# A change to a kernel

A Trainium2 kernel in raw Bass. Each change is traced through the code before it is run; then its result is given, and at the end why.

## The inputs

The reference program's inputs, by name, type and shape:

~~~text
x: float32 [2, 512, 1024]
ctx_4096: float32 [2, 1024, 1024]
L0_attn_Wqkv: float32 [1024, 768]
L0_attn_bqkv: float32 [768]
L0_attn_Wo: float32 [256, 1024]
L0_attn_bo: float32 [1024]
L0_xattn_x1_scale: float32 [1]
L0_xattn_x1_zp: float32 [1]
L0_xattn_x2_scale: float32 [1]
L0_xattn_x2_zp: float32 [1]
L0_ffn_c1_w: float32 [16, 1024]
L0_ffn_c2_w: float32 [3584, 16]
L0_ffn_w1: float32 [3584, 1024]
L0_ffn_w2t: float32 [3584, 1024]
~~~

## The kernel

This version passes the check below. Parts that the changes do not touch are left out, as marked.

~~~python
from contextlib import ExitStack
import concourse.bass as bass
from concourse import mybir
P = 128
F32 = mybir.dt.float32
F32R = mybir.dt.float32r
BF16 = mybir.dt.bfloat16
ALU = mybir.AluOpType
ACT = mybir.ActivationFunctionType
AX = mybir.AxisListType
KB = 1024
BANK = 512
# ... lines 13 to 20 left out
def job_order():
    both = lambda kind, a: [(kind, a, 0), (kind, a, 1)]
# ... lines 23 to 34 left out
    jobs += both("T3", 0) + both("T3", 1) + both("XA", 7)
    for t in range(2, 6):
        jobs += both("T3", t)
    jobs += [("U", 0)] + both("T3", 6) + both("T3", 7)
    return jobs
JOBS = job_order()
NJ = len(JOBS)
PLAIN = 1
FIRST_ORDER = [(0, 0), (1, 0), (0, 1), (1, 1)]
FAST_ORDER = [(0, 0), (1, 1), (0, 1), (1, 0)]
C_BANK = {(0, 0): 4, (0, 1): 2, (1, 1): 1, (1, 0): 0}
FIRST_C_BANK = {(0, 0): 5, (1, 0): 0, (0, 1): 1, (1, 1): 2}
FIRST_BANKS = [3, 4, 5, 1, 2, 0, 3, 4, 5, 1, 2, 0, 3, 4, 5, 1]
# ... lines 48 to 54 stand in the diff
VAR_ORDER = [(1, t) for t in range(7)] + [(2, 0), (1, 7)] + [(2, t) for t in range(1, 8)]
HI_KINDS = ("T1", "Q", "V", "PT", "O", "T3")
def nth(*job):
    return JOBS.index(job)
def last_in(b):
    return max(n for n in range(NJ) if n % RING == b)
def nth_hi(*job):
    return sum(j[0] in HI_KINDS for j in JOBS[:nth(*job)])
def nth_chain(rnd, t):
    return next(n for n, (r, first, count) in enumerate(CHAINS) if r == rnd and first <= t < first + count)
def decoder_layer(nc, x_in, xT_in, ctx_in, wqkv, bqk, bv, wo, bo, s1, z1, s2, z2, c1, c2, w1, w2, out):
    D = x_in.shape[2]
    NT = x_in.shape[0]
# ... lines 68 to 72 left out
    RANK = c1.shape[2]
    SLOTS = P // RANK
    BLK = 64
    NG = c2.shape[0]
    GH = c2.shape[2]
    GJ = GH // P
    SB = TB * P
    PAIRS = NT // 2
    SCALE = 1.0 / 16.0
# ... lines 82 to 121 left out
    H = KD // 2
# ... lines 123 to 134 left out
    T_raw = {n: at(f"T{n}_raw", kb, [P, H, SB], F32) for n, kb in ((1, 104), (2, 128), (3, 120), (4, 128))}
    B11_raw = at("B11_raw", 120, [P, H, SB], F32)
# ... lines 137 to 142 left out
    c2_raw = at("c2_raw", 204, [P, GH], F32)
    c2_stack = at("c2_stack", 205, [P, GH], F32R)
# ... lines 145 to 167 left out
    inv1, inv2, s12, d1, d2, cs, rb_mul, rb_add = (qd[:, i:i + 1] for i in range(8))
# ... lines 169 to 173 left out
    q1_sum = small("q1_sum", [P, NT], F32)
    pinv = small("pinv", [P, NT], F32)
    rowbias = small("rowbias", [P, NT], F32)
# ... lines 177 to 180 left out
    with ExitStack() as ctx:
# ... lines 182 to 198 left out
        c2_loaded = sem("c2_loaded")
# ... lines 200 to 206 left out
        order_ready = sem("order_ready")
# ... lines 208 to 210 left out
        bank_free = sem("bank_free")
# ... lines 212 to 237 left out
        q1_done = sem("q1_done")
# ... lines 239 to 243 left out
        rowbias_ready = sem("rowbias_ready")
# ... lines 245 to 250 left out
        A_hi_done = sem("A_hi_done")
        A_lo_done = sem("A_lo_done")
# ... lines 253 to 256 left out
        late_lo_done = sem("late_lo_done")
        T_summing = sem("T_summing")
        T_hi_done = sem("T_hi_done")
        T_lo_done = sem("T_lo_done")
        mask_loaded = [sem(f"mask_loaded{n}") for n in range(PAIRS)]
        turning = sem("turning")
        masked = sem("masked")
        c2_done = sem("c2_done")
        c2_hi_done = sem("c2_hi_done")
        score_done = sem("score_done")
# ... lines 267 to 275 left out
        def job_bank(*job):
            return bank[nth(*job) % RING]
# ... lines 278 to 290 left out
        NU = 2 * NT
# ... lines 292 to 326 left out
        def _(sp):
# ... lines 328 to 358 left out
            def load_c2(g):
                for i in range(SLOTS):
                    sp.dma_start(c2_raw[RANK * i:RANK * (i + 1), :], c2[g]).then_inc(c2_loaded, 16)
# ... lines 362 to 368 left out
            def turn_q1(t):
                if t >= 4:
                    sp.wait_ge(mm_done, nth("XA", t - 4, 1) + 1)
                sp.wait_ge(q1_done, t + 1)
# ... lines 373 to 379 left out
            sp.wait_ge(c2_done, 1)
            load_c2(1)
            def turn_mask(g, n):
                sp.wait_ge(pick_ready, g * PAIRS + (n + 1))
                sp.sem_inc(turning, 1)
                half = slice(2 * (n % 2), 2 * (n % 2) + 2)
# ... lines 386 to 388 left out
            def next_group(g, last):
# ... lines 390 to 392 left out
                if not last:
                    sp.wait_ge(c2_done, g + 2)
# ... lines 395 to 398 left out
                sp.wait_ge(unit_done, g * NU + NU)
# ... lines 400 to 406 left out
            for p in range(1, NU - 2, 2):
                t = tile_order(NG - 1)[p // 2]
                sp.wait_ge(unit_added, (NG - 1) * NU + p + 1)
                sp.dma_start(out[t], x[:, t, :]).then_inc(stored, 16)
            t = tile_order(NG - 1)[NT - 1]
            for n, c in ((NU - 1, slice(0, BANK)), (NU + 1, slice(BANK + GH, D))):
                sp.wait_ge(unit_added, (NG - 1) * NU + n)
# ... lines 414 to 416 left out
        def _(pool):
# ... lines 418 to 421 left out
            for n, i in enumerate(W_ORDER):
                for h in range(2):
# ... lines 424 to 428 left out
                    nc.gpsimd.tensor_tensor(W_lo[:, i, k, :], W_raw[:, i, k, :], W_hi[:, i, k, :].bitcast(F32),
                                            ALU.subtract).then_inc(W_lo_done, 1)
            pool.wait_ge(bias_loaded, 48)
            def add_bo(*tiles):
                for t in tiles:
# ... lines 434 to 437 left out
                    nc.gpsimd.tensor_tensor(x[:, t, :], x[:, t, :], bo_b[:, :], ALU.add).then_inc(bo_added, 1)
            def lo_xT(p):
                for h in range(2):
                    pool.wait_ge(xT_hi_done, 2 * p + h + 1)
                    at_pair = token_pair(p, h)
                    nc.gpsimd.tensor_tensor(xT_lo[1][at_pair], xT_raw[at_pair], xT_hi[1][at_pair].bitcast(F32),
                                            ALU.subtract).then_inc(xT_lo_done, 1)
# ... lines 445 to 449 left out
            def add_q2(b, i):
# ... lines 451 to 458 left out
                add = q2_sum[b][:, :].bitcast(F32) if i > 1 else q2[b][:, 0, :]
                nc.gpsimd.tensor_tensor(q2_sum[b][:, :], add, q2[b][:, i, :],
                                        ALU.add).then_inc(q2_summed if i == KD - 1 else summing, 1)
            def cut_Wo():
                pool.wait_ge(Wo_hi_done, 1)
                nc.gpsimd.tensor_tensor(Wo_lo[:, :, :], Wo_raw[:, :, :], Wo_hi[:, :, :].bitcast(F32),
                                        ALU.subtract).then_inc(Wo_lo_done, 1)
            def convert_ctx(*tiles):
                for i in tiles:
# ... lines 468 to 470 left out
                    nc.gpsimd.tensor_scalar(q2[i // KD][:, i % KD, :], ctx_slot[i % 4], -(ROUND + CENTRE), 1.0,
                                            ALU.add, ALU.mult).then_inc(q2_done, 1)
# ... lines 473 to 490 left out
            nc.gpsimd.tensor_tensor(odd, c1_wide.to_broadcast([P, KD, SLOTS // 2, RANK]), odd.bitcast(F32),
                                    ALU.subtract).then_inc(c1_done, 1)
            for i in range(1, KD):
                add_q2(1, i)
            def add_corr(t):
                pool.wait_ge(normed, TB + t + 1)
                pool.wait_ge(bank_free, nth("CB", t // TB, 1) + 1)
                nc.gpsimd.tensor_tensor(x[:, t, :], x[:, t, :], corr[:, t // TB, :], ALU.add).then_inc(corr_added, 1)
            def norm3(t):
                pool.wait_ge(rstd_ready, nth_chain(2, t) + 1)
                if t >= 4:
                    pool.wait_ge(mm_done, nth("T3", t - 4, 1) + 1)
                nc.gpsimd.tensor_scalar(xn3[t % 4][:, :], x[:, t, :], rstd[:, t:t + 1], nmr[:, t:t + 1], ALU.mult,
                                        ALU.add).then_inc(normed3, 1)
            def lo_A(g, i, raw, hi, lo):
                pool.wait_ge(A_hi_done, cuts_before(g) + (i + 1))
                nc.gpsimd.tensor_tensor(lo[:, :, :], raw[:, :, :], hi[:, :, :].bitcast(F32), ALU.subtract).then_inc(A_lo_done, 1)
            def lo_w2(g, j):
                pool.wait_ge(w2_hi_done, g * GJ + (j + 1))
                nc.gpsimd.tensor_tensor(w2_lo[:, j, :], w2_raw[:, j, :], w2_hi[:, j, :].bitcast(F32), ALU.subtract).then_inc(w2_lo_done, 1)
            def plain_lo(g, i):
                lo_A(g, i, raws[i], (slot0, slot1, slot2, cut_tmp)[i], (lo_A11, lo_r12, lo_r21, lo_r22)[i])
            steps = [0]
            def T_step(dst, a, b, op, part):
                a, b = (v[:, :, part].bitcast(F32) for v in (a, b))
                nc.gpsimd.tensor_tensor(dst[:, :, part], a, b, op).then_inc(T_summing, 1)
                steps[0] += 1
                pool.wait_ge(T_summing, steps[0])
            def sum_T2(half):
                T_step(T_raw[2], B22[0], T_raw[1], ALU.subtract, tokens(half))
                T_step(T_raw[2], T_raw[2], B22[1], ALU.add, tokens(half))
            def sum_T3(half):
                T_step(T_raw[3], T_raw[2], B11_raw, ALU.subtract, tokens(half))
            def sum_T4(half):
                T_step(T_raw[4], B21[0], T_raw[2], ALU.subtract, tokens(half))
                T_step(T_raw[4], T_raw[4], B21[1], ALU.add, tokens(half))
            def lo_T(n, half):
                pool.wait_ge(T_hi_done, T_CUTS.index((n, half)) + 1)
                m = tokens(half)
                nc.gpsimd.tensor_tensor(T_lo[n][:, :, m], T_raw[n][:, :, m], T_hi[n][:, :, m].bitcast(F32),
                                        ALU.subtract).then_inc(T_lo_done, 1)
            plain_lo(0, 0)
            for t in range(NT):
                add_corr(t)
            nc.gpsimd.iota(order[:, :], pattern=[[-1, BLK]], base=BLK, channel_multiplier=0,
# ... lines 536 to 547 stand in the diff
            lo_T(1, 0)
            lo_T(2, 0)
            lo_w2(0, 0)
            lo_w2(0, 1)
            pool.wait_ge(bank_free, NJ)
            lo_T(1, 1)
# ... lines 554 to 559 stand in the diff
            lo_T(3, 1)
            lo_T(4, 0)
            lo_T(4, 1)
            def combine(g, n, dst, a, b, op):
                nc.gpsimd.tensor_tensor(dst[:, :, :], a[:, :, :], b[:, :, :], op).then_inc(comb_done, 1)
                pool.wait_ge(comb_done, fast(g, 4, n))
            def add_mask(g, dst, part, r, b):
                for n in range(2):
                    pool.wait_ge(mask_loaded[2 * b + n], (g - PLAIN) * 16 + 16)
                nc.gpsimd.tensor_tensor(by_tile(dst), by_tile(part), mask_of(r, b), ALU.add).then_inc(masked, 1)
            with pool.Fori(PLAIN, NG) as g:
                pool.wait_ge(r_loaded[2], g * 16 + 16)
                pool.wait_ge(r_loaded[3], g * 16 + 16)
                combine(g, 0, tmp, r21, r22, ALU.add)
                lo_A(g, 0, r11, slot0, lo_A11)
                lo_A(g, 1, tmp, slot1, lo_S1)
                combine(g, 1, tmp, tmp, r11, ALU.subtract)
                combine(g, 2, r21, r11, r21, ALU.subtract)
                pool.wait_ge(r_loaded[1], g * 16 + 16)
                combine(g, 3, r11, r12, tmp, ALU.subtract)
# ... lines 580 to 593 left out
        def _(act):
            def roots(rnd, t):
# ... lines 596 to 601 left out
                nc.scalar.activation(sdev[:, s], var[rnd][:, s] if on_act(rnd, t) else mv[:, s, 1], ACT.Sqrt, bias=eps,
                                     scale=4.0).then_inc(sdev_ready, 1)
            def variance(rnd, t):
# ... lines 605 to 608 left out
                nc.scalar.activation(spread[:, n % 2, :], x[:, t, :], ACT.Square, bias=mean32[rnd][:, t:t + 1],
                                     scale=1.0 / 32.0, accum_out=var[rnd][:, t:t + 1]).then_inc(var_done, 1)
            def norm(rnd, t):
# ... lines 612 to 616 left out
                if rnd == 1 and t >= 2:
                    act.wait_ge(q1_done, t - 1)
                dst = xn[:, t % 2, :]
                mul, add = (qmul, qadd) if rnd == 1 else (rstd, nmr)
                func = ACT.Relu if rnd == 1 else ACT.Identity
                nc.scalar.activation(dst, x[:, t, :], func, bias=add[:, t:t + 1],
                                     scale=mul[:, t:t + 1]).then_inc(normed, 1)
            def hi_T(rnd, t, h):
                job = ("T1" if rnd == 0 else "T3", t, h)
                act.wait_ge(mm_done, nth(*job) + 1)
                nc.scalar.activation(
                    xT_hi[t // TB][:, 4 * h:4 * h + 4, (t % TB) * P:(t % TB + 1) * P],
# ... lines 629 to 638 stand in the diff
                        act.wait_ge(xT_normed, p + 1)
                    else:
                        act.wait_ge(bank_free, nth("R", p) + 1)
                    at_pair = token_pair(p, h)
                    nc.scalar.activation(xT_hi[1][at_pair], xT_raw[at_pair], ACT.Copy).then_inc(xT_hi_done, 1)
            def hi_W(i, h):
                act.wait_ge(W_loaded[i][h], 16)
                k = slice(h * KD // 2, (h + 1) * KD // 2)
                nc.scalar.activation(W_hi[:, i, k, :], W_raw[:, i, k, :], ACT.Copy).then_inc(W_hi_done, 1)
            def hi_Q(b, c):
# ... lines 649 to 652 left out
                nc.scalar.activation(dst[:, c % DC, :], job_bank("Q", b, c)[:, :], ACT.Identity,
                                     bias=bqk_s[:, c:c + 1], scale=1.0).then_inc(hi_done, 1)
            def hi_V(b, i):
# ... lines 656 to 658 left out
                if (b, i) == (0, 0):
                    for s, pv in enumerate(value_halves(0, 0)):
                        last = nc.scalar.activation(v_hi[0][:, s, :], pv, ACT.Copy)
                    last.then_inc(hi_done, 1)
                    return
                nc.scalar.activation(v_hi[b][:, 2 * i:2 * i + 2, :],
                                     job_bank("V", b, i)[:, :].rearrange("p (t d) -> p t d", t=2),
                                     ACT.Copy).then_inc(hi_done, 1)
            def exp(b, i):
# ... lines 668 to 673 left out
                nc.scalar.activation(probs[:, i, :], job_bank("S", b, i)[:, :], ACT.Exp, bias=nbias[:, n:n + 1],
                                     scale=SCALE, accum_out=psum_row[:, n:n + 1]).then_inc(exp_done, 1)
            def hi_PT(b, i):
                act.wait_ge(mm_done, nth("PT", b, i) + 1)
                nc.scalar.activation(pT_hi[:, :, i * P:(i + 1) * P],
                                     job_bank("PT", b, i)[:, :].rearrange("p (k m) -> p k m", k=TB),
                                     ACT.Copy).then_inc(hi_done, 1)
            def hi_O(b, c):
                act.wait_ge(mm_done, nth("O", b, c) + 1)
                nc.scalar.activation(oT_hi[b][:, c, :], job_bank("O", b, c)[:, :], ACT.Copy).then_inc(hi_done, 1)
            def scale_ctx(i):
                act.wait_ge(ctx_loaded[i % 4], 16 * (i // 4 + 1))
                nc.scalar.activation(ctx_slot[i % 4], ctx_slot[i % 4], ACT.Relu, bias=qp[:, 3:4],
                                     scale=inv2).then_inc(ctx_scaled, 1)
            def centre_q1(t):
# ... lines 689 to 695 left out
                nc.scalar.activation(q1[:, t % 4, :], xn[:, t % 2, :], ACT.Identity, bias=uncentre, scale=1.0,
                                     accum_out=q1_sum[:, t:t + 1]).then_inc(q1_done, 1)
            def hi_A(g, i, src, slot):
                nc.scalar.activation(slot[:, :, :], src[:, :, :], ACT.Copy).then_inc(A_hi_done, 1)
            def plain_hi(g, i):
                if i == 0:
                    act.wait_ge(mm_done, nth("O", 1, 1) + 1)
                act.wait_ge(r_loaded[i], 16 * g + 16)
                hi_A(g, i, raws[i], (slot0, slot1, slot2, cut_tmp)[i])
            def hi_w2(g, j):
                act.wait_ge(w2_loaded[j], g * 16 + 16)
                if isinstance(g, int) and g == 0:
                    act.wait_ge(mm_done, nth("XA", NT - 1, 1) + 1)
                nc.scalar.activation(w2_hi[:, j, :], w2_raw[:, j, :], ACT.Copy).then_inc(w2_hi_done, 1)
            def hi_T_sum(n, half):
                if n == 1:
                    act.wait_ge(bank_free, nth("T3", 5 + 2 * half, 0) + 1)
                elif n == 2:
                    if half == 0:
                        act.wait_ge(T_summing, 2)
                    else:
                        act.wait_ge(bank_free, NJ)
                elif n == 3:
                    act.wait_ge(T_summing, 3 + half)
                    act.wait_ge(hid_done, 4 * PLAIN)
                else:
                    act.wait_ge(T_summing, 6 + 2 * half)
                    act.wait_ge(T_lo_done, T_CUTS.index((3, half)) + 1)
                m = tokens(half)
                nc.scalar.activation(T_hi[n][:, :, m], T_raw[n][:, :, m], ACT.Copy).then_inc(T_hi_done, 1)
            def copy_p1(g):
                act.wait_ge(prod_done, fast(g, PRODS, 0))
                nc.scalar.activation(p1, bank[0][:, :], ACT.Copy).then_inc(p1_copied, 1)
            def hi_u(b):
                if b == 0:
                    act.wait_ge(mm_done, nth("U", 0) + 1)
# ... lines 732 to 737 stand in the diff
                else:
                    act.wait_ge(sum_done, summed(g, f"c{r + 1}{b + 1}"))
                    if (r, b) == (1, 1):
                        act.wait_ge(masked, fast(g, MASKED, 1))
# ... lines 742 to 752 left out
            both(hi_T, 0, 0)
            hi_W(W_ORDER[0], 1)
            both(hi_T, 0, 1)
# ... lines 756 to 759 left out
            both(hi_T, 0, 2)
            hi_W(W_ORDER[1], 1)
            hi_V(0, 0)
            both(hi_T, 0, 3)
# ... lines 764 to 796 left out
            nc.scalar.activation(Wo_hi[:, :, :], Wo_raw[:, :, :], ACT.Copy).then_inc(Wo_hi_done, 1)
# ... lines 798 to 806 left out
            nc.scalar.activation(c1_cut[:, :, :, :], c1_wide.to_broadcast([P, KD, SLOTS, RANK]),
                                 ACT.Copy).then_inc(c1_hi_done, 1)
# ... lines 809 to 820 left out
            plain_hi(0, 0)
# ... lines 822 to 845 left out
            variance(2, 4)
            variance(2, 5)
            roots(2, 4)
            hi_first(0)
# ... lines 850 to 865 stand in the diff
            hi_w2(0, 1)
            hi_T_sum(2, 0)
            hi_T_sum(1, 1)
            hi_T_sum(2, 1)
# ... lines 870 to 878 stand in the diff
            both(hi_T_sum, 4)
            with act.Fori(PLAIN, NG) as g:
                act.wait_ge(hid_done, g * 4)
                act.wait_ge(r_loaded[0], g * 16 + 16)
# ... lines 883 to 903 left out
            t, c = tile_order(NG - 1)[NT - 1], slice(BANK, BANK + GH)
            act.wait_ge(unit_added, NG * NU)
            act.dma_start(out[t][:, c], x[:, t, c]).then_inc(stored, 16)
        @block.vector
        def _(dve):
# ... lines 909 to 913 left out
            def free(ins):
                ins.then_inc(bank_free, 1)
            def stats_of(t, kind=None):
                for n in range(2):
                    if kind:
                        dve.wait_ge(bank_free, nth(kind, t, n) + 1)
# ... lines 920 to 922 left out
            def mean_of(rnd, kind, t):
                dve.wait_ge(bank_free, nth(kind, t, 1) + 1)
                nc.vector.tensor_scalar(mean32[rnd][:, t:t + 1], row_sum[rnd][:, t:t + 1], -1.0 / (32 * D), None,
                                        ALU.mult).then_inc(mean_ready, 1)
            def norm_scale(rnd, t):
# ... lines 928 to 934 left out
                link(nc.vector.scalar_tensor_tensor(newt[:, s], variances, EPS, rinv[:, s], ALU.add, ALU.mult))
                link(nc.vector.scalar_tensor_tensor(root[:, s], sdev[:, s], 0.25, newt[:, s], ALU.mult, ALU.add))
                link(nc.vector.reciprocal(rstd_ps[:, s], root[:, s]))
                if rnd == 1:
                    nc.vector.tensor_scalar(qmul[:, s], rstd_ps[:, s], inv1, None, ALU.mult)
                    link(nc.vector.scalar_tensor_tensor(nmr_ps[:, s], mean, minus, rstd_ps[:, s], ALU.mult, ALU.mult))
                    nc.vector.tensor_scalar(qadd[:, s], nmr_ps[:, s], inv1, qp[:, 1:2], ALU.mult,
                                            ALU.add).then_inc(rstd_ready, 1)
                else:
                    nc.vector.reciprocal(rstd[:, s], root[:, s])
                    nc.vector.scalar_tensor_tensor(nmr[:, s], mean, minus, rstd_ps[:, s], ALU.mult,
                                                   ALU.mult).then_inc(rstd_ready, 1)
            def lo_T(rnd, t, halves=(0, 1)):
                for h in halves:
                    job = ("T1" if rnd == 0 else "T3", t, h)
                    dve.wait_ge(hi_done, nth_hi(*job) + 1)
                    k, m = slice(4 * h, 4 * h + 4), slice((t % TB) * P, (t % TB + 1) * P)
                    if rnd == 2 and t < TB and h == 0:
                        dve.wait_ge(B11_copied, t + 1)
                    ins = nc.vector.tensor_tensor(
                        xT_lo[t // TB][:, k, m], job_bank(*job)[:, :].rearrange("p (k m) -> p k m", k=4),
                        xT_hi[t // TB][:, k, m].bitcast(F32), ALU.subtract)
                    if rnd == 2 and (t, h) in SUMMED:
                        ins.then_inc(late_lo_done, 1)
                    else:
# ... lines 960 to 967 stand in the diff
                free(nc.vector.tensor_tensor(T_raw[2][:, :, m], job_bank("T3", t, 1)[:, :].rearrange("p (k m) -> p k m", k=4),
                                             T_raw[1][:, :, m], ALU.subtract))
            def norm_xT(p):
                dve.wait_ge(mm_done, nth("R", p) + 1)
                dve.wait_ge(xT_loaded, 16)
                row = job_bank("R", p)[:, :].rearrange("p (s o m) -> p s o m", s=2, o=1)
                scale, shift = (row[:, s].to_broadcast([P, 4, 2 * P]) for s in range(2))
                for h in range(2):
                    part = xT_raw[token_pair(p, h)]
                    link(nc.vector.tensor_tensor(part, part, scale, ALU.mult))
                    last = nc.vector.tensor_tensor(part, part, shift, ALU.add)
                    if h == 0:
                        last.then_inc(xT_normed, 1)
                free(last)
            def lo_Q(b, c):
                dve.wait_ge(hi_done, nth_hi("Q", b, c) + 1)
                hi, lo = (q_hi, q_lo) if c < DC else (k_hi, k_lo)
                free(nc.vector.scalar_tensor_tensor(
                    lo[b][:, c % DC, :], job_bank("Q", b, c)[:, :], bqk_s[:, c:c + 1],
                    hi[b][:, c % DC, :].bitcast(F32), ALU.add, ALU.subtract))
            def lo_V(b, i):
                dve.wait_ge(mm_done, nth("V", b, i) + 1)
                if (b, i) == (0, 0):
                    for pv in value_halves(0, 0):
                        last = nc.vector.tensor_tensor(pv, pv, bv_b[:, :], ALU.add)
                    last.then_inc(vbias_added, 1)
                    dve.wait_ge(hi_done, nth_hi("V", 0, 0) + 1)
                    for s, pv in enumerate(value_halves(0, 0)):
                        last = nc.vector.tensor_tensor(v_lo[0][:, s, :], pv, v_hi[0][:, s, :].bitcast(F32), ALU.subtract)
# ... lines 997 to 999 left out
                nc.vector.tensor_tensor(
                    pv, pv, bv_b[:, :].rearrange("p (o d) -> p o d", o=1).to_broadcast([P, 2, HD]),
                    ALU.add).then_inc(vbias_added, 1)
# ... lines 1003 to 1005 left out
            def maxima(b):
                for i in range(TB):
# ... lines 1008 to 1010 left out
                    nc.vector.tensor_scalar(nbias[:, n:n + 1], smax[:, n:n + 1], -SCALE, None,
                                            ALU.mult).then_inc(nbias_ready, 1)
# ... lines 1013 to 1017 left out
            def lo_PT(b, i):
                dve.wait_ge(hi_done, nth_hi("PT", b, i) + 1)
                m = slice(i * P, (i + 1) * P)
                free(nc.vector.tensor_tensor(pT_lo[:, :, m],
                                             job_bank("PT", b, i)[:, :].rearrange("p (k m) -> p k m", k=TB),
                                             pT_hi[:, :, m].bitcast(F32), ALU.subtract))
            def lo_O(b, c):
                dve.wait_ge(hi_done, nth_hi("O", b, c) + 1)
                free(nc.vector.tensor_tensor(oT_lo[b][:, c, :], job_bank("O", b, c)[:, :],
                                             oT_hi[b][:, c, :].bitcast(F32), ALU.subtract))
            def add_WO(t):
                dve.wait_ge(bo_added, t + 1)
                dve.wait_ge(mm_done, nth("WO", t, 1) + 1)
                if on_act(1, t):
                    nc.vector.scalar_tensor_tensor(x[:, t, :], job_pair("WO", t), pinv[:, t:t + 1], x[:, t, :], ALU.mult,
                                                   ALU.add, accum_out=row_sum[1][:, t:t + 1]).then_inc(bank_free, 2)
                    mean_of(1, "WO", t)
                else:
                    nc.vector.scalar_tensor_tensor(x[:, t, :], job_pair("WO", t), pinv[:, t:t + 1], x[:, t, :], ALU.mult,
                                                   ALU.add).then_inc(bank_free, 2)
            def round_ctx(i):
                r = ctx_slot[i % 4]
                dve.wait_ge(ctx_scaled, i + 1)
                nc.vector.tensor_scalar(r, r, QMAX, ROUND, ALU.min, ALU.add).then_inc(ctx_rounded, 1)
            def round_q1(t):
                r = xn[:, t % 2, :]
                dve.wait_ge(normed, TB + t + 1)
                nc.vector.tensor_scalar(r, r, QMAX, ROUND, ALU.min, ALU.add).then_inc(q1_rounded, 1)
            def copy_CB(b):
                for n in range(2):
# ... lines 1048 to 1057 stand in the diff
                nc.vector.scalar_tensor_tensor(x[:, t, :], job_pair("XA", t), s12, x[:, t, :], ALU.mult, ALU.add,
                                               accum_out=row_sum[2][:, t:t + 1]).then_inc(bank_free, 2)
                mean_of(2, "XA", t)
            def lo_u(b):
                dve.wait_ge(u_hi_done, b + 1)
                for q in (1, 3):
                    quarter = slice(32 * q, 32 * q + 32)
                    lo = u_stack[quarter, b * SB:(b + 1) * SB]
                    ins = nc.vector.tensor_tensor(lo, u_bank[b][quarter, :], lo.bitcast(F32), ALU.subtract)
                    if q == 3 and b == 0:
                        free(ins)
                    else:
                        ins.then_inc(u_stacked, 1)
            def cut_c2(g, off=0):
# ... lines 1072 to 1082 stand in the diff
                i = n
                sc = score_bank[n % 2][:, :].rearrange("p (b w) -> p b w", w=BLK)
                plain = isinstance(g, int) and g < PLAIN
                pk = pick[:, 2 * i:2 * i + 2, :] if plain else pick_pair[:, n % 2, :, :]
                pk = pk.rearrange("p t (b w) -> p (t b) w", w=BLK)
                wide = [P, BANK // BLK, BLK]
                od = order[:, :].rearrange("p (o w) -> p o w", o=1).to_broadcast(wide)
                top = bmax[:, :].rearrange("p (b o) -> p b o", o=1).to_broadcast(wide)
                first = cmax[:, :].rearrange("p (b o) -> p b o", o=1).to_broadcast(wide)
                dve.wait_ge(score_done, g * PAIRS + (n + 1))
                link(nc.vector.tensor_reduce(bmax[:, :], sc, AX.X, ALU.max), off)
                link(nc.vector.tensor_tensor(sc, sc, top, ALU.is_equal), off)
                link(nc.vector.tensor_tensor(sc, sc, od, ALU.mult), off)
                link(nc.vector.tensor_reduce(cmax[:, :], sc, AX.X, ALU.max), off)
                if not plain and n >= 2:
                    dve.wait_ge(mask_loaded[n - 2], (g - PLAIN) * 16 + 16)
                elif not plain and not (isinstance(g, int) and g == PLAIN):
                    dve.wait_ge(mask_loaded[n + 2], (g - PLAIN) * 16)
                nc.vector.tensor_tensor(pk, sc, first, ALU.subtract).then_inc(pick_ready, 1)
            def lo_h(g, r, b):
                dve.wait_ge(h_hi_done, g * 4 + (c_order(g).index((r, b)) + 1))
                s = slice(b * SB, (b + 1) * SB)
                nc.vector.scalar_tensor_tensor(h_lo[:, r, s], bank[c_bank(g, r, b)][:, :], 0.0,
                                               h_hi[:, r, s].bitcast(F32), ALU.max, ALU.subtract).then_inc(h_lo_done, 1)
            def add_sum(dst, src, part):
                return nc.vector.tensor_tensor(dst, bank[src][:, :], part, ALU.add).then_inc(sum_done, 1)
# ... lines 1109 to 1128 left out
            def make_c22(g):
# ... lines 1130 to 1132 left out
                nc.vector.tensor_tensor(by_tile(bank[1][:, :]), by_tile(bank[1][:, :]), mask_of(1, 1),
                                        ALU.add).then_inc(sum_done, 1)
# ... lines 1135 to 1138 left out
            def add_unit(g, p):
                t, n = tile_order(g)[p // 2], p % 2
                c = slice(n * BANK, (n + 1) * BANK)
                dve.wait_ge(unit_done, g * NU + (p + 1))
                if isinstance(g, int) and g == 0:
                    if p == 0:
                        dve.wait_ge(rowbias_ready, 1)
                        dve.wait_ge(normed3, NT)
                    nc.vector.scalar_tensor_tensor(x[:, t, c], bank[unit_banks(g)[p]][:, :], rowbias[:, t:t + 1],
                                                   x[:, t, c], ALU.add, ALU.add).then_inc(unit_added, 1)
                else:
                    nc.vector.tensor_tensor(x[:, t, c], bank[unit_banks(g)[p]][:, :], x[:, t, c],
                                            ALU.add).then_inc(unit_added, 1)
# ... lines 1152 to 1189 left out
            nc.vector.scalar_tensor_tensor(rb_add, rb_mul, float(D), d1, ALU.mult, ALU.mult).then_inc(qp_ready, 1)
# ... lines 1191 to 1213 left out
            nc.vector.tensor_scalar(ones_r[:, :], id_f[:, :], 0.0, 1.0, ALU.mult, ALU.add).then_inc(ones_r_ready, 1)
# ... lines 1215 to 1250 left out
            add_XA(6)
            norm_scale(2, 4)
            lo_T(2, 0)
            lo_T(2, 1)
# ... lines 1255 to 1294 stand in the diff
            def fast_start(g):
                make_u2(g)
                make_u4(g)
            def fast_rest(g):
# ... lines 1299 to 1311 left out
            links = 1 + 4 * PAIRS
            with dve.Fori(PLAIN, NG - 1) as g:
                off = (g - PLAIN) * links
                dve.wait_ge(score_done, g * PAIRS + PAIRS)
                cut_c2(g + 1, off)
# ... lines 1317 to 1321 left out
            for p in range(NU - 1):
                add_unit(NG - 1, p)
            t = tile_order(NG - 1)[NT - 1]
            for n in range(2):
                c = slice(BANK + n * GH, BANK + (n + 1) * GH)
                dve.wait_ge(unit_done, NG * NU + n)
                nc.vector.tensor_tensor(x[:, t, c], bank[unit_banks(NG - 1)[NU - 1 - 4 * n]][:, 0:GH], x[:, t, c],
                                        ALU.add).then_inc(unit_added, 1)
        @block.tensor
        def _(pe):
            def take_bank(*job):
                n = nth(*job)
                if n >= RING:
                    pe.wait_ge(bank_free, n - RING + 1)
            def made(*job):
                pe.wait_ge(bank_free, nth(*job) + 1)
# ... lines 1338 to 1392 left out
            def project_qk(b, c):
                take_bank("Q", b, c)
                if b == 0:
                    pe.wait_ge(W_lo_done, 2 * W_ORDER.index(c // DC) + 2)
# ... lines 1397 to 1451 left out
            def column_sums(b):
                pe.wait_ge(ones_r_ready, 1)
                pe.wait_ge(q2_summed, b + 1)
                for n in range(2):
                    take_bank("CB", b, n)
                    nc.tensor.matmul(job_bank("CB", b, n)[:, :], ones_r[:, :], q2_sum[b][:, n * BANK:(n + 1) * BANK],
                                     start=True, stop=True).then_inc(mm_done, 1)
            def quantised_product(t):
# ... lines 1460 to 1464 left out
                for n in range(2):
                    take_bank("XA", t, n)
                    for k in range(KD):
                        last = nc.tensor.matmul(job_bank("XA", t, n)[:, :], q1T[:, t % 4, k, :],
# ... lines 1469 to 1471 left out
            def rank_projection(b):
                if b == 0:
                    take_bank("U", 0)
                else:
                    pe.wait_ge(bank_free, last_in(U1_BANK) + 1)
                if b == 0:
                    pe.wait_ge(c1_done, 1)
                for part in (xT_hi, xT_lo):
                    if part is xT_hi:
                        pe.wait_ge(hi_done, nth_hi("T3", TB * b + 3, 1) + 1)
# ... lines 1482 to 1488 stand in the diff
                                                part[b][:, k, :], start=k == 0 and part is xT_hi,
                                                stop=k == KD - 1 and part is xT_lo)
                last.then_inc(u1_done if b else mm_done, 1)
            def score_pair(g, n):
                if n == 0:
                    pe.wait_ge(c2_done, g + 1)
                if isinstance(g, int) and g == 0:
                    if n == 0:
                        pe.wait_ge(u_stacked, 1)
                        pe.wait_ge(bank_free, nth("U", 0) + 1)
                    if n == 2:
                        pe.wait_ge(u_stacked, 3)
                    if n >= 2:
                        pe.wait_ge(pick_ready, n - 1)
                else:
                    pe.wait_ge(pick_ready, g * PAIRS + (n - 1))
                for s in range(2):
                    t = 2 * n + s
                    last = nc.tensor.matmul(score_bank[n % 2][:, s * GH:(s + 1) * GH], u_stack[:, t * P:(t + 1) * P],
                                            c2_stack[:, :], start=True, stop=True)
                last.then_inc(score_done, 1)
# ... lines 1510 to 1517 left out
            def hidden_mask(g, r, b):
                pe.wait_ge(pick_ready, g * PAIRS + 2 * b + 2)
                for i in range(TB):
                    last = nc.tensor.matmul(bank[c_bank(g, r, b)][:, i * P:(i + 1) * P],
                                            pick[:, TB * b + i, r * P:(r + 1) * P], id_b[:, :], start=False,
# ... lines 1523 to 1529 stand in the diff
                    pe.wait_ge(unit_added, before * NU + (last_unit_on(before, b) + 1))
            def plain_hidden(g, r, b, between=lambda n: None):
                dst = bank[c_bank(g, r, b)][:, :]
                hidden_bank(g, c_bank(g, r, b))
                for a in range(2):
                    i = 2 * r + a
                    pe.wait_ge(A_lo_done, cuts_before(g) + i + 1)
                    product(dst, (slot0, slot1, slot2, cut_tmp)[i], (lo_A11, lo_r12, lo_r21, lo_r22)[i], xT_block(a, b),
                            a == 0, False, lambda k: between(H * a + k))
            def fast_hidden(g):
                def cut_ready(i):
                    pe.wait_ge(A_lo_done, cuts_before(g) + (i + 1))
# ... lines 1542 to 1546 left out
                pe.wait_ge(T_lo_done, T_CUTS.index((1, 1)) + 1)
# ... lines 1548 to 1550 left out
                pe.wait_ge(T_lo_done, T_CUTS.index((2, 1)) + 1)
# ... lines 1552 to 1557 left out
                pe.wait_ge(T_lo_done, T_CUTS.index((3, 1)) + 1)
# ... lines 1559 to 1563 left out
                pe.wait_ge(T_lo_done, T_CUTS.index((4, 1)) + 1)
                pe.wait_ge(p1_copied, fast(g, 1, 0))
                product(bank[0][:, :], slot0, lo_r22, (T_hi[4], T_lo[4]), True, True).then_inc(hid_done, 1)
            def take_unit_bank(g, p):
                banks = unit_banks(g)
                b = banks[p]
                if b in banks[:p]:
                    before = max(q for q in range(p) if banks[q] == b)
                    pe.wait_ge(unit_added, g * NU + (before + 1))
                elif b in [c_bank(g, *c) for c in c_order(g)]:
                    pe.wait_ge(h_lo_done, g * 4 + ([c_bank(g, *c) for c in c_order(g)].index(b) + 1))
                elif b == 3 and not (isinstance(g, int) and g < PLAIN):
                    pe.wait_ge(sum_done, summed(g, "v22"))
                else:
                    if b == U1_BANK:
                        pe.wait_ge(u_stacked, 3)
                    hidden_bank(g, b)
# ... lines 1581 to 1589 stand in the diff
                    m, c = slice(t * P, (t + 1) * P), slice(n * BANK, (n + 1) * BANK)
                    take_unit_bank(g, p)
                    dst = bank[unit_banks(g)[p]][:, :]
                    parts = [(dst, c)]
                    if last_group and p == NU - 1:
                        spare = bank[unit_banks(g)[p - 4]]
                        parts = [(b[:, 0:GH], slice(c.start + i * GH, c.start + (i + 1) * GH)) for i, b in enumerate((dst, spare))]
                        pe.wait_ge(unit_added, g * NU + p - 3)
# ... lines 1598 to 1605 left out
                    if not last_group and p in (1, 4, 9, 13):
                        score_pair(g + 1, (1, 4, 9, 13).index(p))
# ... lines 1608 to 1655 left out
                transpose_norm(2, t)
            rank_projection(0)
            def within(steps):
                def between(n):
# ... lines 1660 to 1676 stand in the diff
                outputs(g)
                fast_hidden(g + 1)
            outputs(NG - 1, True)
def kernel(x, ctx_4096, L0_attn_Wqkv, L0_attn_bqkv, L0_attn_Wo, L0_attn_bo, L0_xattn_x1_scale, L0_xattn_x1_zp,
# ... lines 1681 to 1686 left out
    B, S, D = x.shape
# ... lines 1688 to 1714 left out
~~~

## The check

Each version is built for the chip and then run in the instruction-level simulator with its race detector on. The run must end, and the outputs must be finite and agree with the reference within bounds. A version can fail by a data race, a semaphore race, a deadlock, NaN or inf, wrong values, a read of memory that it has not written, or a refusal by the build. The simulator fills memory that was never written with NaN and refuses most reads of bytes that still belong to an earlier tile. The race detector takes semaphore waits and drains, with what follows from them, as order. Queue order serves between TensorE's matmuls and transposes, except in the row-tile case below; on another engine it does not order a compute instruction's write after an earlier compute instruction's read, whatever the distance. It also counts as data races, when nothing orders them, two engines on one PSUM bank and 32-partition quadrant, reads included; two matmuls from different row tiles of one tiling mode into one bank and quadrant; and two Pool instructions in which different Q7 cores both read or both write the same 16 partitions, the cores being counted from each operand's start partition. A wait on an engine's compute instruction covers its earlier compute instructions. Most reads of SBUF or PSUM bytes last written under another tensor's name are refused, padding included.

## Change 1, to the kernel above

~~~diff
--- before.py
+++ after.py
@@ -48,7 +48,7 @@
 UNIT_BANKS = [5, 3, 4, 1, 2, 0, 5, 3, 4, 1, 2, 0, 5, 3, 4, 1]
 SUMS = ("u2", "u4", "c11", "u7", "v22", "c22", "c12", "c21")
 PRODS, MASKED = 3, 3
-SUMMED = [(4, 0), (5, 0), (6, 0), (6, 1), (7, 0), (7, 1)]
+SUMMED = [(t, h) for t in range(4, 8) for h in range(2)]
 T_CUTS = [(1, 0), (2, 0), (1, 1), (2, 1), (3, 0), (3, 1), (4, 0), (4, 1)]
 CHAINS = [(0, 0, 1), (0, 1, 1), (0, 2, 2), (0, 4, 4), (1, 0, 2), (1, 2, 2), (1, 4, 2), (1, 6, 2), (2, 0, 2), (2, 2, 2), (2, 4, 2), (2, 6, 2)]
 W_ORDER = (2, 0, 1)
@@ -536,12 +536,24 @@
                            allow_small_or_imprecise_dtypes=True).then_inc(order_counted, 1)
             pool.wait_ge(order_counted, 1)
             nc.gpsimd.tensor_scalar(order[:, :], order[:, :], PICK_STEP, 0.0, ALU.mult, ALU.add).then_inc(order_ready, 1)
+            def lo_c2(g):
+                if g == 0:
+                    pool.wait_ge(A_lo_done, 2)
+                else:
+                    pool.wait_ge(T_summing, steps[0])
+                pool.wait_ge(c2_hi_done, g + 1)
+                half = slice(P // 2, P)
+                nc.gpsimd.tensor_tensor(c2_stack[half, :], c2_raw[half, :], c2_stack[half, :].bitcast(F32),
+                                        ALU.subtract).then_inc(c2_done, 1)
+                pool.wait_ge(c2_done, g + 1)
             for t in range(6):
                 norm3(t)
-            for i in range(1, 4):
-                plain_lo(0, i)
+            plain_lo(0, 1)
+            lo_c2(0)
             for t in range(6, NT):
                 norm3(t)
+            plain_lo(0, 2)
+            plain_lo(0, 3)
             pool.wait_ge(mm_done, nth("XA", NT - 1, 1) + 1)
             pool.wait_ge(bank_free, nth("T3", 5, 1) + 1)
             sum_T2(0)
@@ -554,6 +566,7 @@
             lo_T(2, 1)
             sum_T3(0)
             sum_T3(1)
+            lo_c2(1)
             sum_T4(0)
             sum_T4(1)
             lo_T(3, 0)
@@ -629,10 +642,10 @@
                     job_bank(*job)[:, :].rearrange("p (k m) -> p k m", k=4), ACT.Copy).then_inc(hi_done, 1)
             def hi_first(t):
                 hi_T(2, t, 0)
+                hi_T(2, t, 1)
                 nc.scalar.activation(B11_raw[:, :, t * P:(t + 1) * P],
                                      job_bank("T3", t, 0)[:, :].rearrange("p (k m) -> p k m", k=4),
                                      ACT.Copy).then_inc(B11_copied, 1)
-                hi_T(2, t, 1)
             def hi_xT(p):
                 for h in range(2):
                     if h == 0:
@@ -732,6 +745,12 @@
                 else:
                     act.wait_ge(u1_done, 1)
                 nc.scalar.activation(u_stack[:, b * SB:(b + 1) * SB], u_bank[b][:, :], ACT.Copy).then_inc(u_hi_done, 1)
+            def hi_c2(g):
+                act.wait_ge(c2_loaded, (g + 1) * 16 * SLOTS)
+                nc.scalar.activation(c2_stack[:, :], c2_raw[:, :], ACT.Copy).then_inc(c2_hi_done, 1)
+            def row_biases():
+                nc.scalar.activation(rowbias[:, :], q1_sum[:, :], ACT.Identity, bias=rb_add,
+                                     scale=rb_mul).then_inc(rowbias_ready, 1)
             def hi_h(g, r, b):
                 if isinstance(g, int) and g < PLAIN:
                     act.wait_ge(hid_done, 4 * g + c_order(g).index((r, b)) + 1)
@@ -850,16 +869,18 @@
             hi_first(1)
             variance(2, 6)
             plain_hi(0, 1)
+            hi_c2(0)
             hi_first(2)
             hi_first(3)
-            plain_hi(0, 2)
-            plain_hi(0, 3)
             both(hi_T, 2, 4)
             both(hi_T, 2, 5)
             variance(2, 7)
             roots(2, 6)
             hi_u(0)
+            plain_hi(0, 2)
+            plain_hi(0, 3)
             hi_T_sum(1, 0)
+            row_biases()
             both(hi_T, 2, 6)
             both(hi_T, 2, 7)
             hi_w2(0, 0)
@@ -870,9 +891,8 @@
             hi_u(1)
             hi_h(0, *FIRST_ORDER[0])
             hi_h(0, *FIRST_ORDER[1])
-            act.wait_ge(c2_loaded, 2 * 16 * SLOTS)
             act.wait_ge(score_done, PAIRS)
-            nc.scalar.activation(c2_stack[:, :], c2_raw[:, :], ACT.Copy).then_inc(c2_hi_done, 1)
+            hi_c2(1)
             hi_h(0, *FIRST_ORDER[2])
             hi_h(0, *FIRST_ORDER[3])
             both(hi_T_sum, 3)
@@ -960,8 +980,8 @@
                         free(ins)
             def make_T1(t):
                 m = slice((t - TB) * P, (t - TB + 1) * P)
-                free(nc.vector.tensor_tensor(T_raw[1][:, :, m], job_bank("T3", t, 0)[:, :].rearrange("p (k m) -> p k m", k=4),
-                                             B11_raw[:, :, m], ALU.subtract))
+                nc.vector.tensor_tensor(T_raw[1][:, :, m], job_bank("T3", t, 0)[:, :].rearrange("p (k m) -> p k m", k=4),
+                                        B11_raw[:, :, m], ALU.subtract).then_inc(bank_free, 2 if t < 6 else 1)
             def make_T2(t):
                 m = slice((t - TB) * P, (t - TB + 1) * P)
                 dve.wait_ge(bank_free, nth("T3", t, 0) + 1)
@@ -1048,10 +1068,6 @@
                     dve.wait_ge(mm_done, nth("CB", b, n) + 1)
                     free(nc.vector.tensor_scalar(corr[:, b, n * BANK:(n + 1) * BANK], job_bank("CB", b, n)[:, :],
                                                  cs, None, ALU.mult))
-            def row_biases():
-                dve.wait_ge(q1_done, NT)
-                nc.vector.tensor_scalar(rowbias[:, :], q1_sum[:, :], rb_mul, rb_add, ALU.mult,
-                                        ALU.add).then_inc(rowbias_ready, 1)
             def add_XA(t):
                 dve.wait_ge(corr_added, t + 1)
                 dve.wait_ge(mm_done, nth("XA", t, 1) + 1)
@@ -1072,11 +1088,6 @@
                 dve.wait_ge(c2_loaded, g * (16 * SLOTS) + 16 * SLOTS)
                 half = slice(P // 2, P)
                 link(nc.vector.tensor_copy(c2_stack[:, :], c2_raw[:, :]), off)
-                nc.vector.tensor_tensor(c2_stack[half, :], c2_raw[half, :], c2_stack[half, :].bitcast(F32),
-                                        ALU.subtract).then_inc(c2_done, 1)
-            def late_c2():
-                half = slice(P // 2, P)
-                dve.wait_ge(c2_hi_done, 1)
                 nc.vector.tensor_tensor(c2_stack[half, :], c2_raw[half, :], c2_stack[half, :].bitcast(F32),
                                         ALU.subtract).then_inc(c2_done, 1)
             def pick_first(g, n, off=0):
@@ -1255,40 +1266,33 @@
             add_XA(7)
             lo_T(2, 2)
             lo_T(2, 3)
-            for t in (4, 5):
-                lo_T(2, t, (0,))
-                make_T1(t)
-                lo_T(2, t, (1,))
+            lo_T(2, 4)
+            lo_T(2, 5)
             norm_scale(2, 6)
+            make_T1(4)
+            make_T1(5)
             lo_u(0)
-            cut_c2(0)
-            row_biases()
+            dve.wait_ge(order_ready, 1)
+            pick_first(0, 0)
             lo_T(2, 6)
             lo_T(2, 7)
             for t in (6, 7):
                 make_T1(t)
                 make_T2(t)
-            dve.wait_ge(order_ready, 1)
-            pick_first(0, 0)
             pick_first(0, 1)
             lo_u(1)
-            pick_first(0, 2)
             lo_h(0, 0, 0)
             lo_h(0, 1, 0)
+            pick_first(0, 2)
             pick_first(0, 3)
-            dve.wait_ge(score_done, PAIRS)
-            late_c2()
             lo_h(0, 0, 1)
             lo_h(0, 1, 1)
             def unit_sums(g, off=0):
-                lead = 2 if isinstance(g, int) and g == 0 else 0
-                for p in range(lead):
-                    add_unit(g, p)
                 pick_first(g + 1, 0, off)
-                for p in range(lead, lead + 4):
+                for p in range(4):
                     add_unit(g, p)
                 pick_first(g + 1, 1, off)
-                for p in range(lead + 4, NU):
+                for p in range(4, NU):
                     add_unit(g, p)
                 pick_first(g + 1, 2, off)
                 pick_first(g + 1, 3, off)
@@ -1482,7 +1486,6 @@
                     elif b == 0:
                         made("T3", TB - 1, 1)
                     else:
-                        pe.wait_ge(bank_free, nth("T3", 5, 1) + 1)
                         pe.wait_ge(late_lo_done, len(SUMMED))
                     for k in range(KD):
                         last = nc.tensor.matmul(u_bank[b][:, :], c1_cut[:, k].rearrange("p s r -> p (s r)"),
@@ -1523,7 +1526,9 @@
                                             stop=i == TB - 1)
                 last.then_inc(hid_done, 1)
             def hidden_bank(g, b):
-                if isinstance(g, int) and g == 0:
+                if isinstance(g, int) and g == 0 and JOBS[last_in(b)] == ("T3", 5, 1):
+                    pe.wait_ge(late_lo_done, SUMMED.index((5, 1)) + 1)
+                elif isinstance(g, int) and g == 0:
                     pe.wait_ge(bank_free, last_in(b) + 1)
                 else:
                     before = g - 1
@@ -1581,9 +1586,6 @@
             def outputs(g, last_group=False):
                 for p in range(NU):
                     t, n = tile_order(g)[p // 2], p % 2
-                    if p == 1 and isinstance(g, int) and g == 0:
-                        hidden_mask(g, 0, 1)
-                        hidden_mask(g, 1, 1)
                     if p % NT == 0:
                         first_half = isinstance(g, int) and g == 0
                         pe.wait_ge(h_lo_done, g * 4 + (4 if p else 2 if first_half else 3))
@@ -1660,17 +1662,17 @@
                     for f, *a in steps.get(n, ()):
                         f(0, *a)
                 return between
-            plain_hidden(0, 0, 0)
+            plain_hidden(0, 0, 0, within({6: [(score_pair, 0)], 7: [(score_pair, 1)]}))
             transpose_norm(2, 6)
             transpose_norm(2, 7)
-            score_pair(0, 0)
-            score_pair(0, 1)
             plain_hidden(0, 1, 0)
             rank_projection(1)
             pe.wait_ge(id_b_ready, 1)
-            plain_hidden(0, 0, 1, within({4: [(hidden_mask, 0, 0), (hidden_mask, 1, 0)],
+            plain_hidden(0, 0, 1, within({1: [(hidden_mask, 0, 0), (hidden_mask, 1, 0)],
                                           5: [(score_pair, 2)], 7: [(score_pair, 3)]}))
             plain_hidden(0, 1, 1)
+            hidden_mask(0, 0, 1)
+            hidden_mask(0, 1, 1)
             outputs(PLAIN - 1)
             fast_hidden(PLAIN)
             with pe.Fori(PLAIN, NG - 1) as g:
~~~

### Trace

1. The diff, in order.
 - SUMMED grows from 6 to 8 entries, adding (4,1) and (5,1).
 - Pool gains `lo_c2(g)`, placed after `plain_lo(0, 1)` and after `sum_T3(1)`. `plain_lo(0, 2)` and `plain_lo(0, 3)` move behind `norm3(6)` and `norm3(7)`.
 - `hi_first` does both `hi_T` before the B11 copy.
 - ACT gains `hi_c2` and `row_biases`; `plain_hi(0, 2)` and `(0, 3)` move after `hi_u(0)`.
 - `make_T1` adds 2 to bank_free for t = 4, 5.
 - DVE loses `row_biases`, `late_c2`, `cut_c2(0)` and the two leading units; its calls are reordered.
 - `rank_projection(1)` drops a bank_free wait. `hidden_bank` takes late_lo_done for the bank of T3(5,1).
 - PE moves score pairs and masks.

2. bank_free totals. Before, t=4 freed its two banks through `make_T1` and `lo_T(...,(1,))`. Now (4,1) is in SUMMED, so `lo_T` increments late_lo_done and `make_T1(4)` adds 2. The sum per tile is 2 both ways. The end of JOBS is T3(4,0)=NJ-9, (4,1)=NJ-8, (5,0)=NJ-7, (5,1)=NJ-6, U=NJ-5, then T3(6,0) to (7,1)=NJ-4 to NJ-1. DVE runs `make_T1(4)`, `make_T1(5)`, `lo_u(0)`, so counts reach NJ-7, NJ-5, NJ-4 in job order. For t=6, 7 `make_T1` and `make_T2` give one each, ending at NJ.

3. Does a +2 free a bank while somebody still reads it? `lo_T(2, 4)` waits hi_done for both halves and precedes `make_T1(4)` on DVE. A wait on `make_T1` covers it, so ACT and DVE reads of both banks lie behind.

4. `hidden_bank(0, 5)`. With a ring of six, as the printed bank assignments suggest, T3(5,1) at NJ-6 is the last job in its bank, since five jobs follow. The value is SUMMED.index((5,1))+1 = 4. DVE increments in the order (4,0), (4,1), (5,0), (5,1), so 4 is the last reader of that bank. `make_T1(5)` reads the (5,0) bank, another one. `rank_projection(1)` waits for 8 of 8, which covers the dropped wait. Closed.

5. Does delaying `make_T1(4)` starve the PE? U at NJ-5 needs jobs through NJ-11 freed, which are earlier tiles. T3(6,1) needs T3(4,0) and T3(7,1) needs T3(5,0); both are freed before DVE can block in `pick_first(0, 0)`. No cycle.

6. `hi_first`. The B11 copy reads bank T3(t,0) after `hi_T(2,t,1)`. `dve.wait_ge(B11_copied, t + 1)` stands before `lo_T(2,t,0)`, so the free follows the copy. T3(t,1) needs only jobs six back, so ACT waiting for it holds nothing up.

7. c2, group 0. `hi_c2(0)` waits c2_loaded 16*SLOTS, copies the stack, and raises c2_hi_done to 1. Pool waits for 1, then subtracts on partitions 64 to 127; the operands are SBUF and legal for Pool. c2_done becomes 1. SP's `load_c2(1)` waits for 1, behind both c2_raw readers.

8. Do Q7 cores clash, as the operands start at partition 64? `pool.wait_ge(A_lo_done, 2)` covers `plain_lo(0, 1)` and everything earlier on Pool. The wait on c2_done g+1 afterwards bars the next instruction. For g=1, `T_summing >= steps[0]` covers `sum_T3(1)`. The Trainium skill's GPSIMD page says that consecutive Pool instructions are no barrier between Q7 cores, and asks for a wait on the producer's semaphore where one reads partitions that a different core wrote in the preceding one.

9. c2, group 1. `hi_c2(1)` follows `score_done >= PAIRS`, so all group-0 readers of c2_stack are done. c2_hi_done is 2, c2_done 2. The loop's `cut_c2(2)` waits score_done 2*PAIRS, and those scores waited c2_done 2. Pool and DVE increments are therefore ordered; no wait can be met by the wrong one.

10. `row_biases` on ACT has no wait, yet q1_sum is ACT's accumulator output. The Trainium skill's VectorE page warns that a same-engine read after write goes stale, a ScalarE accumulator included. Is there an indirect wait? `turn_q1(7)` on SP waits `q1_done` 8 and feeds q1T to XA(7) on PE. `hi_T(2, 4)` on ACT then waits mm_done for a job after XA(7). That gives the order, provided the left-out PE wait on q1T stands as in the passing code. rb_mul and rb_add are written by DVE long before its later XA work, which the same chain and the bank_free chain cover.
 The value is rb_mul*q1_sum+rb_add as before; `add_unit(0, 0)` waits rowbias_ready 1.

11. PE and DVE walk. `plain_hidden(0,0,0)` at n=6 issues score 0. It needs c2_done 1 (Pool after A_lo 2, which the a=1 half needs anyway), u_stacked 1 and bank_free for U, all from `lo_u(0)`, which DVE reaches without new PE work. `pick_first(0,0)` then runs on DVE. T3(6) and T3(7) follow on PE, and DVE goes through `lo_T` and `make_T1/T2`. `pick_first(0,1)` needs score 1, issued at n=7.

12. `rank_projection(1)` gets late_lo 8. In `plain_hidden(0,0,1)` the masks at n=1 need pick_ready 2, already reachable. Score 2 at n=5 needs u_stacked 3 from `lo_u(1)`. `lo_h` for (0,0) and (1,0) needs the n=1 masks through `hi_h`. Then picks 2 and 3 follow scores 2 and 3. The final masks need pick_ready 4 and come after `plain_hidden(0,1,1)`. hid_done still rises in FIRST_ORDER.

13. First unit sums. DVE now blocks at once in `pick_first(1, 0)`. PE issues units 0 and 1 in banks 3 and 4, which need u_stacked 3 and bank_free NJ, not unit_added. Score (1,0) at p=1 needs c2_done 2. Pool reaches `lo_c2(1)` after T2/T3 work, and ACT reaches `hi_c2(1)` after score_done 4; neither waits on units. `hi_T_sum(4)` comes after `hi_c2(1)`, so ACT and Pool do not wait in a circle.

14. Moved cuts. A_hi_done and A_lo_done keep the order 0, 1, 2, 3. `plain_hidden(0,1,0)` waits for 3 and 4, and `norm3(6)`, `norm3(7)` need nothing from that product. Whether the bytes of c2_stack at 205 KiB, now written earlier, had a former occupant is in left-out lines; nothing printed shows a clash.

15. Weighing. Every count and dependency traced closes. The riskiest new access is ACT's read of q1_sum in `row_biases`, closed by `act.wait_ge(mm_done, ...)` in `hi_T(2, 4)` through XA(7) and q1_done 8. Second is the earlier write of c2_stack, whose earlier tenant, if any, is unseen. The forecast is a pass.

Verdict before the run: it passes the check (chance of passing: 80 in 100).

### Result

The version passed the check. It also gave the right result on a Trainium2 chip.

## Why change 1 passed

A near version failed with a data race:

~~~text
RaceCondition: Serialization hazard (Pool instruction with Q7 core 4 reading SBUF partitions 64-79 then Pool instruction with Q7 core 0 reading SBUF partitions 64-79): the earlier instruction is Pool instruction #75 and engine Pool is only synchronized with Pool instructions through #70 when the current instruction issues; two Q7 cores both reading, or both writing, the same 16 SBUF partitions at the same time can corrupt data and hang the Pool engine (seen on trn2 hardware). Make the Pool engine wait for the earlier instruction's completion before it issues the current one.
Earlier instruction:
[cut]
~~~

From that version to this one:

~~~diff
--- before.py
+++ after.py
@@ -538,8 +538,13 @@
             nc.gpsimd.tensor_scalar(order[:, :], order[:, :], PICK_STEP, 0.0, ALU.mult, ALU.add).then_inc(order_ready, 1)
             def lo_c2(g):
+                if g == 0:
+                    pool.wait_ge(A_lo_done, 2)
+                else:
+                    pool.wait_ge(T_summing, steps[0])
                 pool.wait_ge(c2_hi_done, g + 1)
                 half = slice(P // 2, P)
                 nc.gpsimd.tensor_tensor(c2_stack[half, :], c2_raw[half, :], c2_stack[half, :].bitcast(F32),
                                         ALU.subtract).then_inc(c2_done, 1)
+                pool.wait_ge(c2_done, g + 1)
             for t in range(6):
                 norm3(t)
~~~

The riskiest place is `lo_c2` on Pool. It reads and writes `c2_stack[half, :]`, which starts at partition 64, while its neighbours start at partition 0. By the message's rule, with cores counted from the operand's start, Q7 core 0 serves partitions 64-79 in `lo_c2` and core 4 serves them in the neighbours. Two cores both reading, or both writing, those partitions need a completion wait between the instructions.

The near version has only `pool.wait_ge(c2_hi_done, g + 1)`, an ACT signal. Its message reports Pool synchronized through #70 when the earlier instruction is #75. The pair is likely an instruction among the `norm3` calls or `plain_lo(0, 1)`, then `lo_c2(0)`; the message's cut leaves it unnamed. In this version `pool.wait_ge(A_lo_done, 2)` is met only when `plain_lo(0, 0)` and `plain_lo(0, 1)` have completed, which covers earlier Pool work as well.

The opposite edge, core 0 in `lo_c2` and then core 4 in `norm3(6)` or `sum_T4(0)`, is closed by `pool.wait_ge(c2_done, g + 1)`. Omitting that line alone is not run. For g = 1 the entry wait repeats the `pool.wait_ge(T_summing, steps[0])` that already ends `T_step`. The GPSIMD page also says that consecutive Pool instructions are no barrier between cores.

The trace in hindsight. The forecast was right. Step 8 decided it: it asked about the partition-64 start and closed both edges with the waits that the near version lacks. Step 13 is false in "bank_free NJ": `hidden_bank` waits `last_in(b) + 1`, or `late_lo_done` 4 for the bank of T3(5,1), and banks 3 and 4 cannot both end at job NJ-1. The order it argued is unaffected. Step 4 took a ring of six and step 10 the PE wait on q1T from left-out lines, and step 14 left to them whether the `c2_stack` bytes had an earlier tenant. The passing run found no race or deadlock at these places, and the chip result was right.

To carry over. When a Pool instruction on operands starting at partition 64 is placed among Pool instructions starting at partition 0, check for a wait on Pool's own completion both before and after it; a wait on another engine's semaphore need not cover the preceding Pool instructions.
